# Cross-attention phase: the probability-times-value products and output evacuation regrouped from two head pairs to four, with a five-slot transposed-probability ring

A Trainium2 kernel in raw Bass, reviewed for correctness before it was run.

## The reference

~~~python
import numpy as np
import jax
import jax.numpy as jnp
def _softmax(x, axis=-1):
    return jax.nn.softmax(x, axis=axis)
def _gelu(x):
    return jax.nn.gelu(x, approximate=True)
def _silu(x):
    return jax.nn.silu(x)
def _sigmoid(x):
    return jax.nn.sigmoid(x)
def _layernorm(x, axis=-1, eps=1e-05):
    m = jnp.mean(x, axis=axis, keepdims=True)
    v = jnp.var(x, axis=axis, keepdims=True)
    return (x - m) / jnp.sqrt(v + eps)
def _scatter_add(tgt, idx, src, axis=0):
    return tgt.at[idx].add(src)
def _segment_sum(src, seg, n):
    return jax.ops.segment_sum(src, seg, n)
kernel_name = 'mk_perceiver_d1_seqx_r4_7771d5'
def setup_inputs(seed: int=0):
    np.random.seed(seed)
    _w = jnp.asarray
    def _rec_inputs():
        import jax
        import jax.numpy as jnp
        _rk = jax.random.key(seed)
        x = -0.000125 + 0.9999 * jax.random.normal(jax.random.fold_in(_rk, 1), (64, 64, 256), jnp.float32)
        _lenS = 64 - jax.random.randint(jax.random.fold_in(_rk, 7), (64,), 0, max(1, 64 // 4) + 1, jnp.int32)
        _lenS2 = 256 - jax.random.randint(jax.random.fold_in(_rk, 8), (64,), 0, max(1, 256 // 4) + 1, jnp.int32)
        _ctx_768P = jax.random.normal(jax.random.fold_in(_rk, 11), (64, 16, 192), jnp.float32)
        _ctx_768c = jax.random.dirichlet(jax.random.fold_in(_rk, 511), 0.3 * jnp.ones((16,), jnp.float32), (64, 256))
        _ctx_768t = jnp.einsum('bsk,bkd->bsd', _ctx_768c, _ctx_768P)
        _ctx_768t = _ctx_768t * jax.lax.rsqrt(jnp.mean(jnp.square(_ctx_768t)) + 1e-12) * 0.953939
        ctx_768 = 0.00272024 + 0.999456 * (_ctx_768t + 0.3 * jax.random.normal(jax.random.fold_in(_rk, 611), (64, 256, 192), jnp.float32))
        return (x, ctx_768)
    x, ctx_768 = _rec_inputs()
    def _L0_xattn_setup():
        import jax, jax.numpy as jnp
        import numpy as np
        HEADS = 16
        DIM_HEAD = 64
        SCALE = DIM_HEAD ** (-0.5)
        QUERY_DIM = 256
        CONTEXT_DIM = 192
        INNER_DIM = HEADS * DIM_HEAD
        key = jax.random.key(seed)
        ks = jax.random.split(key, 7)
        B, Nq, Nk = (8, 1024, 77)
        x = jax.random.normal(ks[0], (B, Nq, QUERY_DIM), dtype=jnp.float32)
        context = jax.random.normal(ks[1], (B, Nk, CONTEXT_DIM), dtype=jnp.float32)
        Wq = jax.random.normal(ks[2], (QUERY_DIM, INNER_DIM), dtype=jnp.float32) * QUERY_DIM ** (-0.5)
        Wk = jax.random.normal(ks[3], (CONTEXT_DIM, INNER_DIM), dtype=jnp.float32) * CONTEXT_DIM ** (-0.5)
        Wv = jax.random.normal(ks[4], (CONTEXT_DIM, INNER_DIM), dtype=jnp.float32) * CONTEXT_DIM ** (-0.5)
        Wo = jax.random.normal(ks[5], (INNER_DIM, QUERY_DIM), dtype=jnp.float32) * INNER_DIM ** (-0.5)
        bo = jnp.zeros((QUERY_DIM,), dtype=jnp.float32)
        return {'x': x, 'context': context, 'Wq': Wq, 'Wk': Wk, 'Wv': Wv, 'Wo': Wo, 'bo': bo}
    _L0_xattn_all = _L0_xattn_setup()
    _L0_xattn_in = {k: v for k, v in _L0_xattn_all.items() if k in ('Wq', 'Wk', 'Wv', 'Wo', 'bo')}
    del _L0_xattn_all
    def _L0_attn_setup():
        import jax, jax.numpy as jnp
        import numpy as np
        N_HEADS = 16
        HEAD_DIM = 64
        HIDDEN = 256
        key = jax.random.key(seed)
        kx, kq, kk, kv, ko = jax.random.split(key, 5)
        B, S = (1, 1024)
        lim = float(np.sqrt(6.0 / (HIDDEN + N_HEADS * HEAD_DIM)))
        x = jax.random.normal(kx, (B, S, HIDDEN), dtype=jnp.float32)
        wq = jax.random.uniform(kq, (N_HEADS * HEAD_DIM, HIDDEN), jnp.float32, -lim, lim)
        wk = jax.random.uniform(kk, (N_HEADS * HEAD_DIM, HIDDEN), jnp.float32, -lim, lim)
        wv = jax.random.uniform(kv, (N_HEADS * HEAD_DIM, HIDDEN), jnp.float32, -lim, lim)
        wo = jax.random.uniform(ko, (HIDDEN, N_HEADS * HEAD_DIM), jnp.float32, -lim, lim)
        return {'x': x, 'wq': wq, 'wk': wk, 'wv': wv, 'wo': wo}
    _L0_attn_all = _L0_attn_setup()
    _L0_attn_in = {k: v for k, v in _L0_attn_all.items() if k in ('wq', 'wk', 'wv', 'wo')}
    del _L0_attn_all
    def _L0_ffn_setup():
        import jax, jax.numpy as jnp
        import numpy as np
        TOP_K = 2
        key = jax.random.key(seed)
        k1, k2, k3, k4, k5 = jax.random.split(key, 5)
        B, S, D, F, E = (2, 256, 256, 512, 8)
        return {'x': jax.random.normal(k1, (B, S, D), dtype=jnp.float32), 'router_kernel_DE': jax.random.normal(k2, (D, E), dtype=jnp.float32) * 0.02, 'kernel_gating_EDF': jax.random.normal(k3, (E, D, F), dtype=jnp.float32) * 0.02, 'kernel_up_EDF': jax.random.normal(k4, (E, D, F), dtype=jnp.float32) * 0.02, 'kernel_down_EFD': jax.random.normal(k5, (E, F, D), dtype=jnp.float32) * 0.02}
    _L0_ffn_all = _L0_ffn_setup()
    _L0_ffn_in = {k: v for k, v in _L0_ffn_all.items() if k in ('router_kernel_DE', 'kernel_gating_EDF', 'kernel_up_EDF', 'kernel_down_EFD')}
    del _L0_ffn_all
    return {'x': x, 'ctx_768': ctx_768, 'L0_xattn_Wq': _L0_xattn_in['Wq'], 'L0_xattn_Wk': _L0_xattn_in['Wk'], 'L0_xattn_Wv': _L0_xattn_in['Wv'], 'L0_xattn_Wo': _L0_xattn_in['Wo'], 'L0_xattn_bo': _L0_xattn_in['bo'], 'L0_attn_wq': _L0_attn_in['wq'], 'L0_attn_wk': _L0_attn_in['wk'], 'L0_attn_wv': _L0_attn_in['wv'], 'L0_attn_wo': _L0_attn_in['wo'], 'L0_ffn_router_kernel_DE': _L0_ffn_in['router_kernel_DE'], 'L0_ffn_kernel_gating_EDF': _L0_ffn_in['kernel_gating_EDF'], 'L0_ffn_kernel_up_EDF': _L0_ffn_in['kernel_up_EDF'], 'L0_ffn_kernel_down_EFD': _L0_ffn_in['kernel_down_EFD']}
def reference(x, ctx_768, L0_xattn_Wq, L0_xattn_Wk, L0_xattn_Wv, L0_xattn_Wo, L0_xattn_bo, L0_attn_wq, L0_attn_wk, L0_attn_wv, L0_attn_wo, L0_ffn_router_kernel_DE, L0_ffn_kernel_gating_EDF, L0_ffn_kernel_up_EDF, L0_ffn_kernel_down_EFD):
    import jax
    import jax.numpy as jnp
    def _L0_xattn_ref(x, context, Wq, Wk, Wv, Wo, bo):
        import jax, jax.numpy as jnp
        import numpy as np
        HEADS = 16
        DIM_HEAD = 64
        SCALE = DIM_HEAD ** (-0.5)
        QUERY_DIM = 256
        CONTEXT_DIM = 192
        INNER_DIM = HEADS * DIM_HEAD
        B, Nq, _ = x.shape
        Nk = context.shape[1]
        q = x @ Wq
        k = context @ Wk
        v = context @ Wv
        q = q.reshape(B, Nq, HEADS, DIM_HEAD).transpose(0, 2, 1, 3)
        k = k.reshape(B, Nk, HEADS, DIM_HEAD).transpose(0, 2, 1, 3)
        v = v.reshape(B, Nk, HEADS, DIM_HEAD).transpose(0, 2, 1, 3)
        sim = jnp.einsum('bhid,bhjd->bhij', q, k) * SCALE
        attn = jax.nn.softmax(sim, axis=-1)
        out = jnp.einsum('bhij,bhjd->bhid', attn, v)
        out = out.transpose(0, 2, 1, 3).reshape(B, Nq, INNER_DIM)
        return out @ Wo + bo
    def _L0_attn_ref(x, wq, wk, wv, wo):
        import jax, jax.numpy as jnp
        import numpy as np
        N_HEADS = 16
        HEAD_DIM = 64
        HIDDEN = 256
        B, S, _ = x.shape
        scale = HEAD_DIM ** (-0.5)
        def proj(w):
            return jnp.einsum('bsh,eh->bse', x, w).reshape(B, S, N_HEADS, HEAD_DIM).transpose(0, 2, 1, 3)
        q, k, v = (proj(wq), proj(wk), proj(wv))
        scores = jnp.einsum('bhqd,bhkd->bhqk', q, k) * scale
        causal = jnp.tril(jnp.ones((S, S), dtype=bool))
        scores = jnp.where(causal, scores, -jnp.inf)
        probs = jax.nn.softmax(scores, axis=-1)
        out = jnp.einsum('bhqk,bhkd->bhqd', probs, v)
        out = out.transpose(0, 2, 1, 3).reshape(B, S, N_HEADS * HEAD_DIM)
        return jnp.einsum('bse,he->bsh', out, wo)
    def _L0_ffn_ref(x, router_kernel_DE, kernel_gating_EDF, kernel_up_EDF, kernel_down_EFD):
        import jax, jax.numpy as jnp
        import numpy as np
        TOP_K = 2
        E = router_kernel_DE.shape[-1]
        x = x.astype(jnp.float32)
        logits_BSE = jnp.einsum('BSD,DE->BSE', x, router_kernel_DE)
        probs_BSE = jax.nn.softmax(logits_BSE.astype(jnp.float32), axis=-1)
        weights_BSK, indices_BSK = jax.lax.top_k(probs_BSE, TOP_K)
        norm_weights_BSK = jax.nn.softmax(weights_BSK, axis=-1)
        one_hot_BSKE = jax.nn.one_hot(indices_BSK, num_classes=E, dtype=x.dtype)
        full_weights_BSE = jnp.sum(one_hot_BSKE * norm_weights_BSK[..., None], axis=2)
        gating_BSEF = jnp.einsum('BSD,EDF->BSEF', x, kernel_gating_EDF)
        act_BSEF = jax.nn.silu(gating_BSEF)
        up_BSEF = jnp.einsum('BSD,EDF->BSEF', x, kernel_up_EDF)
        fuse_BSEF = act_BSEF * up_BSEF
        down_BSED = jnp.einsum('BSEF,EFD->BSED', fuse_BSEF, kernel_down_EFD)
        out_BSD = jnp.einsum('BSED,BSE->BSD', down_BSED, full_weights_BSE)
        return out_BSD.astype(jnp.float32)
    x = x + _L0_xattn_ref(_layernorm(x, axis=-1), ctx_768, L0_xattn_Wq, L0_xattn_Wk, L0_xattn_Wv, L0_xattn_Wo, L0_xattn_bo)
    x = x + _L0_attn_ref(_layernorm(x, axis=-1), L0_attn_wq, L0_attn_wk, L0_attn_wv, L0_attn_wo)
    x = x + _L0_ffn_ref(_layernorm(x, axis=-1), L0_ffn_router_kernel_DE, L0_ffn_kernel_gating_EDF, L0_ffn_kernel_up_EDF, L0_ffn_kernel_down_EFD)
    return x
_drawn_inputs = setup_inputs
def setup_inputs(seed=0):
    import zlib
    import numpy as np
    out = dict(_drawn_inputs(seed))
    spreads = {'L0_xattn_bo': (0.0, 0.1)}
    factors = {'L0_ffn_router_kernel_DE': 4.71,
     'L0_ffn_kernel_gating_EDF': 4.11,
     'L0_ffn_kernel_up_EDF': 4.085,
     'L0_ffn_kernel_down_EFD': 4.076}
    for name, (base, spread) in spreads.items():
        noise = np.random.default_rng([zlib.crc32(name.encode()), seed]).standard_normal(out[name].shape)
        drawn = base * np.exp(spread * noise) if base else spread * noise
        out[name] = jnp.asarray(drawn.astype(out[name].dtype))
    for name, factor in factors.items():
        out[name] = (out[name] * factor).astype(out[name].dtype)
    return out
~~~

## The kernel before

This version passed the check below.

Parts that the change does not touch are left out, as marked.

~~~python
from contextlib import ExitStack
import concourse.bass as bass
from concourse import mybir
ALU = mybir.AluOpType
ACT = mybir.ActivationFunctionType
AX_X = mybir.AxisListType.X
F32 = mybir.dt.float32
F32R = mybir.dt.float32r
P = 128
HEAD = 64
MIN_TILES = 5
EPS = 1e-5
MASKED = -1e30
DMA = 16
def wait(eng, sem, value):
    if isinstance(value, int) and value <= 0:
        return
    eng.wait_ge(sem, value)
def f32(ap):
    return ap.bitcast(F32)
def split_hi_act(nc, hi, src, scale=None):
    if scale is None:
        return nc.scalar.copy(hi, src)
    return nc.scalar.mul(hi, src, scale)
def round_pool(nc, hi, src, zero):
    return nc.gpsimd.tensor_tensor(hi, src, zero[:].to_broadcast(list(src.shape)), ALU.add)
def split_lo_dve(nc, lo, src, hi, scale=None):
    if scale is None:
        return nc.vector.tensor_tensor(lo, src, f32(hi), ALU.subtract)
# ... lines 30 to 37 left out
def layer_kernel(nc, x, ctx_t, wq, wk, wv, wo, bo, sq, sk, sv, so, router, w_gate, w_up, w_down, out):
    NTOK, D = x.shape
    TILES = NTOK // P
    DC = D // P
    _, C, TJ = ctx_t.shape
    J = TJ // 2
    REM = C - P
    E = wq.shape[1]
    PAIRS = E // P
    GROUPS = TILES // 2
    STEPS = TILES * PAIRS
    EXPERTS, _, F = w_gate.shape
    FC = F // P
    HALF = 512
    SCALE = HEAD ** -0.5
    assert REM == HEAD and DC == 2 and PAIRS == 8 and HALF == 2 * J and E == 2 * HALF
    with ExitStack() as root:
        def sem(name):
            return root.enter_context(nc.semaphore(name))
        def sbuf(stack, name, shape, dt=F32):
            return stack.enter_context(nc.sbuf_tensor(name, shape, dt))
        def psum(stack, name, shape=(P, HALF)):
            return stack.enter_context(nc.psum_tensor(name, list(shape), F32))
# ... lines 61 to 63 left out
        class Weights:
# ... lines 65 to 71 left out
            def split_hi(self, act, n):
                dmas, stage, hi, lo = self.jobs[n]
                act.wait_ge(self.loaded[n], DMA * len(dmas))
                split_hi_act(nc, hi, stage).then_inc(self.his, 1)
            def split_lo(self, dve, n):
                dmas, stage, hi, lo = self.jobs[n]
                dve.wait_ge(self.his, n + 1)
                split_lo_dve(nc, lo, stage, hi).then_inc(self.los, 1)
            def wait_split(self, eng, jobs):
                eng.wait_ge(self.los, jobs)
# ... lines 82 to 100 left out
        def ln_stats(dve, ln, g):
            wait(dve, ln["s_xn"], 2 * g)
            for u in range(2):
                nc.vector.bn_stats(ln["stats"][:, u, :], ln["rows"](g, u)).then_inc(ln["s_stats"], 1)
            wait(dve, ln["s_gate"], g)
            dve.wait_ge(ln["s_stats"], 2 * g + 2)
            nc.vector.memset(ln["gate"][:], 0.0).then_inc(ln["s_gate"], 1)
            for u in range(2):
                nc.vector.bn_aggr(ln["mv"][:, u, :], ln["stats"][:, u, :]).then_inc(ln["s_mv"], 1)
            dve.wait_ge(ln["s_mv"], 2 * g + 2)
            nc.vector.tensor_scalar(ln["veps"][:], ln["mv"][:, :, 1], EPS, None, ALU.add).then_inc(ln["s_veps"], 1)
        def ln_rstd(pool, ln, g):
            pool.wait_ge(ln["s_veps"], g + 1)
# ... lines 114 to 120 left out
        MAX_TILES = 2 * TILES + 1 + (EXPERTS - 2) * MIN_TILES
        SLOT_TILES = MAX_TILES + 1
        ROW = D + EXPERTS
        acc = nc.dram_tensor("acc", (NTOK + P, D), F32, kind="Internal").ap()
        xn_dram = nc.dram_tensor("xn", (NTOK + P, ROW), F32, kind="Internal").ap()
        x_mid = nc.dram_tensor("x_mid", (NTOK, D), F32, kind="Internal").ap()
# ... lines 127 to 131 left out
        CONSTS = 4
# ... lines 133 to 140 left out
        with ExitStack() as ph:
            SLOTS = 3
            x_ring = sbuf(ph, "x_ring", [P, SLOTS, 2, D])
            bo_b = sbuf(ph, "bo_b", [P, D])
            wq_hi, wq_lo = pair_of(ph, "wq", DC * E)
            wkt_hi, wkt_lo = pair_of(ph, "wkt", 2 * PAIRS * 2 * P)
            wv_hi, wv_lo = pair_of(ph, "wv", E)
            wv_rem = sbuf(ph, "wv_rem", [P, E], F32R)
            wo_hi, wo_lo = pair_of(ph, "wo", PAIRS * D)
            ctx_raw = sbuf(ph, "ctx_raw", [P, 2, 2, HALF])
            cx_hi = sbuf(ph, "cx_hi", [P, 2, HALF], F32R)
            cx_lo = sbuf(ph, "cx_lo", [P, 2, HALF], F32R)
            cr_hi = sbuf(ph, "cr_hi", [P, 2, HALF], F32R)
            cr_lo = sbuf(ph, "cr_lo", [P, 2, HALF], F32R)
            q_sb = sbuf(ph, "q_sb", [P, 2, 2, 2 * P], F32R)
            qk_hi = sbuf(ph, "qk_hi", [P, PAIRS, 2, 4, 2, HEAD], F32R)
            qk_lo = sbuf(ph, "qk_lo", [P, PAIRS, 4, 2, HEAD], F32R)
            v_sb = sbuf(ph, "v_sb", [P, 4, E])
            p_sb = sbuf(ph, "p_sb", [P, 4, HALF])
            pt_sb = sbuf(ph, "pt_sb", [P, 4, HALF])
            ot_hi = sbuf(ph, "ot_hi", [P, PAIRS, P], F32R)
            ot_lo = sbuf(ph, "ot_lo", [P, PAIRS, P], F32R)
            xt_hi = sbuf(ph, "xt_hi", [P, DC, 2 * P], F32R)
            xt_lo = sbuf(ph, "xt_lo", [P, DC, 2 * P], F32R)
            nmax = sbuf(ph, "nmax", [P, 4, 2])
            rsum = sbuf(ph, "rsum", [P, 4, 2])
            rinv = sbuf(ph, "rinv", [P, 4, 2])
            ln = ln_buffers(ph, "x", lambda g, u: x_ring[:, g % SLOTS, u, :])
            flat = lambda a: a.rearrange("p k j -> p (k j)")
            p_flat, pt_flat = flat(p_sb[:]), flat(pt_sb[:])
            wk_stage = [v_sb[:, 2 * c:2 * c + 2, HALF:E] for c in range(2)]
            wo_stage = pt_flat
            wk_twice = flat(ctx_raw[:, 1]).rearrange("p (k c h r d) -> p k c h r d", k=2, c=2, h=2, r=2)
            weights = Weights("x", plain_jobs(wq, wq_hi, wq_lo, [pt_flat[:, i * E:(i + 1) * E] for i in range(2)])
                              + [([(p_flat[:, 0:E], wv[0:P, :])], p_flat[:, 0:E], wv_hi[:], wv_lo[:]),
# ... lines 176 to 178 left out
            Q_SPLIT, V_SPLIT, O_SPLIT = 2, 4, 6
            EARLY_WK, WARM = 5, 24
            ODD_PROJ, EVEN_PROJ = {0: 0, 1: 1, 2: 2, 4: 3, 6: 4}, {0: 5, 2: 6, 4: 7}
            ODD_UNIT = {(1, False): 0, (1, True): 1, (2, True): 2, (3, False): 3, (3, True): 4,
# ... lines 183 to 186 left out
            t_ps = psum(ph, "t_ps")
            o_ps = psum(ph, "o_ps")
            m_ps = psum(ph, "m_ps")
            y_ps = psum(ph, "y_ps")
            s_bo, s_next = sem("x_bo_loaded"), sem("x_second_loaded")
            s_more, s_kept = sem("x_more_loaded"), sem("x_kept")
            s_raw = [sem(f"x_ctx_loaded{i}") for i in range(2)]
            s_ctx, s_rem = sem("x_ctx_split"), sem("x_ctx_rem_split")
            s_wk, wk_dup, wk_mm, wk_hi_done, wk_done = sem("x_wk_loaded"), sem("x_wk_doubled"), sem("x_wk_mm"), sem("x_wk_hi"), sem("x_wk_split")
            qk_mm, qk_hi_done, qk_done = sem("x_qk_mm"), sem("x_qk_hi"), sem("x_qk_split")
            v_mm, v_done = sem("x_v_mm"), sem("x_v_copied")
            q_mm, q_hi_done, q_done = sem("x_q_mm"), sem("x_q_hi"), sem("x_q_split")
            xt_mm, xt_hi_done, xt_done = sem("x_xt_mm"), sem("x_xt_hi"), sem("x_xt_split")
            s_mm, max_done, exp_done = sem("x_s_mm"), sem("x_max"), sem("x_exp")
            rinv_done, norm_done = sem("x_rinv"), sem("x_norm")
            t_mm, t_done = sem("x_t_mm"), sem("x_t_copied")
            pv_mm, ot_hi_done, ot_done = sem("x_pv_mm"), sem("x_ot_hi"), sem("x_ot_split")
            y_mm, y_added, bo_added = sem("x_y_mm"), sem("x_y_added"), sem("x_bo_added")
            LAG_S, LAG_T, LAG_PV = 1, 3, 4
            def run_tiles(eng, tile):
                for u in range(2):
                    tile(u, u, first=(u == 0), last=False, look=True)
                with eng.Fori(1, GROUPS - 1) as g:
                    for u in range(2):
                        tile(2 * g + u, u, first=False, last=False, look=True)
                for u in range(2):
                    tile(TILES - 2 + u, u, first=False, last=(u == 1), look=False)
                tile(TILES, 0, first=False, last=False, look=False, drain=True)
            def wk_bank(pair):
                return s_ps[pair % 2] if pair < EARLY_WK else o_ps
            def projection(t, u, p, first, look, drain):
                if first:
                    return (p + 1, p + 1) if p + 1 < PAIRS else None
                if u == 1 and look and p in ODD_PROJ:
                    return PAIRS * (t // 2 + 1) + ODD_PROJ[p], ODD_PROJ[p]
# ... lines 222 to 285 left out
            def _(pool):
# ... lines 287 to 321 left out
                def double_wk(pair):
                    wait(pool, wk_mm, pair - 1)
                    for c in range(2):
                        cols = slice(pair % 4 * P, (pair % 4 + 1) * P)
                        heads = wk_stage[c][:, pair // 4, cols].rearrange("p (h d) -> p h d", h=2)
                        nc.gpsimd.tensor_copy(wk_twice[:, pair % 2, c],
                                              heads.unsqueeze(2).to_broadcast([P, 2, 2, HEAD])).then_inc(wk_dup, 1)
                ln_rstd(pool, ln, 0)
                pool.wait_ge(s_wk, 3 * DMA)
# ... lines 331 to 338 left out
            def _(pe):
# ... lines 340 to 369 left out
                def turn_wk(pair):
                    bank = wk_bank(pair)
                    wait(pe, wk_done, pair - 1)
                    pe.wait_ge(wk_dup, 2 * pair + 2)
                    for h in range(2):
# ... lines 375 to 393 left out
                def tile(t, u, first, last, look, drain=False):
                    for p in range(PAIRS):
# ... lines 396 to 399 left out
                        if first:
                            pe.wait_ge(wk_done, p + 1)
                            absorb(*early[:3], two_banks=True)
                        if first and p == 1:
# ... lines 404 to 421 left out
                            if p == 0:
                                pe.wait_ge(s_ctx, 3 * t + 3)
                                pe.wait_ge(s_rem, t + 1)
                            values(n, u, p)
                        if early is not None and not first:
                            absorb(*early[:3], two_banks=False)
                        if p == PAIRS - 1 and u == 0 and look:
                            turn_x(t // 2 + 1)
                        if (not first if p < LAG_T else cur):
                            pe.wait_ge(norm_done, n - 2)
                            wait(pe, t_done, n - 3)
                            for k in range(4):
                                mm = pe.transpose(t_ps[:, k * P:(k + 1) * P],
                                                  p_sb[:, (p - 3) % 4, k * P:(k + 1) * P], ident[:])
                            mm.then_inc(t_mm, 1)
                        if w == 1 and (not first if p < LAG_PV else cur):
                            pe.wait_ge(t_done, n - 3)
                            pe.wait_ge(v_done, PAIRS * t + (4 if p >= LAG_PV else 0))
                            wait(pe, ot_done, PAIRS // 2 * t + (p - 5) // 2 - 1)
                            if first and p == LAG_PV + 1:
                                pe.wait_ge(wk_done, PAIRS)
                            for q in ((p - 5) % PAIRS, (p - 4) % PAIRS):
                                for b in range(2):
                                    for j in range(2):
                                        k = 2 * b + j
                                        c = (4 * ((p - 5) // 2 % 2) + 2 * (q % 2) + b) * HEAD
                                        for h in range(2):
                                            mm = pe.matmul(o_ps[h * HEAD:(h + 1) * HEAD, c:c + HEAD],
                                                           v_sb[:, k, q * P + h * HEAD:q * P + (h + 1) * HEAD],
                                                           pt_sb[:, q % 4, k * P + h * HEAD:k * P + (h + 1) * HEAD],
                                                           start=(j == 0), stop=(j == 1))
                            mm.then_inc(pv_mm, 2)
                        if p == 4 and not first:
                            if isinstance(t, int) and t == 1:
                                weights.wait_split(pe, O_SPLIT)
                            pe.wait_ge(ot_done, PAIRS // 2 * t)
                            wait(pe, y_added, t - 1)
                            three_pass(pe, y_ps[:, 0:D], [
                                x for q in range(PAIRS) for x in hi_lo(
                                    ot_hi[:, q, :], ot_lo[:, q, :], wo_hi[:, q * D:(q + 1) * D],
                                    wo_lo[:, q * D:(q + 1) * D])]).then_inc(y_mm, 1)
                        if late is not None and not first:
                            absorb(*late[:3], two_banks=False)
                pe.wait_ge(s_const, CONSTS)
                for _ in range(WARM):
                    pe.matmul(y_ps[0:16, 0:16], ident[:, 0:16], ident[:, 0:16], start=True, stop=True)
                turn_x(0)
                for pair in range(EARLY_WK):
                    turn_wk(pair)
                weights.wait_split(pe, Q_SPLIT)
                pe.wait_ge(xt_done, 1)
                project_q(0, 0)
                run_tiles(pe, tile)
            def q_rows(h):
                return slice(h * HEAD, (h + 1) * HEAD)
            def four(a):
                return a.rearrange("p (t q) -> p t q", t=4)
            def o_half(p):
                c = (p - 5) // 2 % 2 * 2 * P
                return o_ps[:, c:c + 2 * P]
            def ot_part(ot, q):
                return ot[:, q - 1:q + 1, :].rearrange("p a t -> p (a t)")
            def wkt_part(wkt, pair):
                return wkt[:, pair * 4 * P:(pair + 1) * 4 * P]
            @block.scalar
            def _(act):
                def q_hi(m, pair):
                    act.wait_ge(q_mm, m + 1)
                    wait(act, qk_mm, 2 * (m - 1))
                    for h in range(2):
                        r = q_rows(h)
                        split_hi_act(nc, q_sb[r, pair % 2, h, :], m_ps[r, 0:2 * P], SCALE).then_inc(q_hi_done, 1)
                def absorbed_hi(m, pair, h, used, two_banks):
                    bank = y_ps if two_banks and h else qk_ps
                    act.wait_ge(qk_mm, 2 * m + h + 1)
                    wait(act, s_mm, used)
                    split_hi_act(nc, qk_hi[:, pair, :, :, h, :],
                                 bank[:].rearrange("p (c t q) -> p c t q", c=2, t=4)).then_inc(qk_hi_done, 1)
                def xt_hi_copy(g):
                    act.wait_ge(xt_mm, g + 1)
                    wait(act, q_mm, PAIRS * g)
                    split_hi_act(nc, xt_hi[:].rearrange("p d t -> p (d t)"), m_ps[:]).then_inc(xt_hi_done, 1)
                def keep_values(n, t, p):
                    act.wait_ge(v_mm, n + 1)
                    wait(act, pv_mm, PAIRS * t - (4 if p < 4 else 0))
                    nc.scalar.copy(v_sb[:, p % 4, p // 4 * HALF:(p // 4 + 1) * HALF], v_ps[:]).then_inc(v_done, 1)
                def wk_hi_copy(pair):
                    act.wait_ge(wk_mm, pair + 1)
                    split_hi_act(nc, wkt_part(wkt_hi, pair), wk_bank(pair)[:]).then_inc(wk_hi_done, 1)
                def tile(t, u, first, last, look, drain=False):
                    for p in range(PAIRS):
# ... lines 513 to 533 left out
                                ex = nc.scalar.activation(p_sb[:, k, b * J:(b + 1) * J], s_ps[1 - w][:, b * J:(b + 1) * J],
                                                          ACT.Exp, bias=nmax[:, k, b:b + 1], scale=1.0,
                                                          accum_out=rsum[:, k, b:b + 1])
                            ex.then_inc(exp_done, 1)
                        if first:
                            if 1 <= p < 3:
                                weights.split_hi(act, V_SPLIT + p - 1)
                            for k in ((p - 1, p) if p == PAIRS - 1 else (p - 1,) if p else ()):
                                keep_values(k, t, k)
                        elif cur:
                            keep_values(n, t, p)
                        if early is not None and not first:
                            absorbed_hi(*early, two_banks=False)
                        if p == PAIRS - 1 and u == 0 and look:
                            xt_hi_copy(t // 2 + 1)
                        if w == 1 and (not first if p < LAG_PV else cur):
                            act.wait_ge(pv_mm, n - 3)
                            if p >= LAG_PV:
                                wait(act, y_mm, t)
                            split_hi_act(nc, ot_part(ot_hi, (p - 4) % PAIRS), o_half(p)).then_inc(ot_hi_done, 1)
                xt_hi_copy(0)
                for pair in range(EARLY_WK):
                    wk_hi_copy(pair)
                for n in range(V_SPLIT):
                    weights.split_hi(act, n)
                q_hi(0, 0)
                run_tiles(act, tile)
            @block.vector
            def _(dve):
                def q_lo(m, pair):
                    dve.wait_ge(q_hi_done, 2 * m + 2)
                    for h in range(2):
                        r = q_rows(h)
                        lo = split_lo_dve(nc, q_sb[q_rows(1 - h), pair % 2, h, :], m_ps[r, 0:2 * P],
                                          q_sb[r, pair % 2, h, :], SCALE)
                    lo.then_inc(q_done, 1)
                def absorbed_lo(m, pair, h, two_banks):
# ... lines 571 to 573 left out
                    rest = qk_hi[REM:P, pair, 1, :, h, :]
                    split_lo_dve(nc, rest, four(bank[REM:P, 2 * P:4 * P]), rest).then_inc(qk_done, 1)
                def xt_lo_copy(g):
                    dve.wait_ge(xt_hi_done, g + 1)
                    split_lo_dve(nc, xt_lo[:].rearrange("p d t -> p (d t)"), m_ps[:],
                                 xt_hi[:].rearrange("p d t -> p (d t)")).then_inc(xt_done, 1)
                def wk_lo_copy(pair):
                    dve.wait_ge(wk_hi_done, pair + 1)
                    split_lo_dve(nc, wkt_part(wkt_lo, pair), wk_bank(pair)[:], wkt_part(wkt_hi, pair)).then_inc(wk_done, 1)
                def tile(t, u, first, last, look, drain=False):
                    for p in range(PAIRS):
# ... lines 585 to 591 left out
                        if (not first if p < LAG_S else cur):
                            dve.wait_ge(s_mm, n)
                            nc.vector.tensor_reduce(nmax[:, (p - 1) % 4, :], s_ps[1 - w][:].rearrange("p (b j) -> p b j", b=2),
                                                    AX_X, ALU.max, negate=True).then_inc(max_done, 1)
                        if behind is not None:
                            absorbed_lo(*behind[:3], two_banks=False)
                        if first:
                            absorbed_lo(*late[:3], two_banks=True)
                            if EARLY_WK + p < PAIRS:
                                wk_lo_copy(EARLY_WK + p)
                        if proj is not None:
                            q_lo(*proj)
                        if early is not None and not first:
                            absorbed_lo(*early[:3], two_banks=False)
                        if first and 1 <= p < 3:
                            weights.split_lo(dve, V_SPLIT + p - 1)
                        if p == PAIRS - 1 and u == 0 and look:
                            xt_lo_copy(t // 2 + 1)
                        if (not first if p < LAG_T else cur):
                            dve.wait_ge(t_mm, n - 2)
                            wait(dve, pv_mm, n - 6)
                            nc.vector.tensor_copy(pt_sb[:, (p - 3) % 4, :], t_ps[:]).then_inc(t_done, 1)
                        if (not first if p < LAG_S else cur):
                            dve.wait_ge(exp_done, n)
                            nc.vector.reciprocal(rinv[:, (p - 1) % 4, :], rsum[:, (p - 1) % 4, :]).then_inc(rinv_done, 1)
                        if w == 1 and (not first if p < LAG_PV else cur):
                            dve.wait_ge(ot_hi_done, PAIRS // 2 * t + (p - 3) // 2)
                            q = (p - 4) % PAIRS
                            split_lo_dve(nc, ot_part(ot_lo, q), o_half(p), ot_part(ot_hi, q)).then_inc(ot_done, 1)
                        if p == 5 and not first:
                            dve.wait_ge(y_mm, t)
                            row = x_ring[:, (t - 1) // 2 % SLOTS, 1 - u, :]
                            nc.vector.tensor_tensor(row, y_ps[:, 0:D], row, ALU.add).then_inc(y_added, 1)
                        if p == 6 and not last and not drain:
                            rem_lo(t + 1, 1 - u)
                        if p == (3 if first else 0) and u == 0 and look:
                            if first:
                                dve.wait_ge(s_next, DMA)
                            else:
                                dve.wait_ge(s_more, DMA * (t // 2))
                            ln_stats(dve, ln, t // 2 + 1)
                        if p == (5 if first else 2) and u == 0 and look:
                            wait(dve, xt_mm, t // 2 + 1)
                            ln_apply(dve, ln, t // 2 + 1)
                def rem_lo(t, u):
                    dve.wait_ge(s_ctx, 3 * t + 2)
                    split_lo_dve(nc, cr_lo[:, u, :], ctx_raw[:, u, 1, :], cr_hi[:, u, :]).then_inc(s_rem, 1)
                def split_wv_rem():
                    dve.wait_ge(weights.his, V_SPLIT)
                    split_lo_dve(nc, wv_rem[REM:P, :], p_flat[REM:P, E:2 * E], wv_rem[REM:P, :]).then_inc(weights.los, 1)
                dve.wait_ge(s_x, DMA)
                ln_stats(dve, ln, 0)
# ... lines 644 to 657 left out
        X_FIRST = 4
# ... lines 659 to 665 left out
        with ExitStack() as ph:
# ... lines 667 to 694 left out
            Q_SPLIT, K_SPLIT, V_SPLIT, O_SPLIT = 2, 4, 6, 8
# ... lines 696 to 710 left out
            LAG_S, LAG_EXP, LAG_NORM, LAG_T, LAG_PV = 1, 2, 3, 4, 5
# ... lines 712 to 738 left out
            def _(pool):
# ... lines 740 to 760 left out
                pool.wait_ge(s_mask, 3)
                nc.gpsimd.memset(mask[HEAD:P, :, 0:HEAD], MASKED).then_inc(s_mask, 1)
                pool.wait_ge(s_mask, 4)
                for g in range(2):
# ... lines 765 to 767 left out
            def _(pe):
# ... lines 769 to 776 left out
                def group(g, x, first, look, look2=False, drain=False):
                    for p in range(PAIRS):
# ... lines 779 to 803 left out
                        if (not first if p < LAG_T else cur):
                            pe.wait_ge(norm_done, n - 3)
                            wait(pe, t_done, n - 4)
                            for k in range(4):
                                mm = pe.transpose(t_ps[:, k * P:(k + 1) * P],
                                                  p_sb[:, (p - 4) % 4, k * P:(k + 1) * P], ident[:])
                            mm.then_inc(t_mm, 1)
                        if w == 0 and (not first if p < LAG_PV else cur):
                            pe.wait_ge(t_done, n - 4)
                            if p or not first:
                                wait(pe, v_done, 4 * g + (2 if p >= LAG_PV else -2 if p == 0 else 0))
                            wait(pe, ot_done, PAIRS // 2 * g + (p - 6) // 2)
                            for q in ((p - 6) % PAIRS, (p - 5) % PAIRS):
                                for u in range(2):
                                    for h in range(2):
                                        k, c = 2 * u + h, (2 * (q % 2) + u) * P
                                        mm = pe.matmul(o_ps[h * HEAD:(h + 1) * HEAD, c:c + P],
                                                       v_sb[:, u, q * P + h * HEAD:q * P + (h + 1) * HEAD],
                                                       pt_sb[:, q % 4, k * P:(k + 1) * P], start=True, stop=True)
                            mm.then_inc(pv_mm, 2)
                        if cur and w == 0:
                            half, u = p // 4, p // 2 % 2
# ... lines 826 to 831 left out
                            three_pass(pe, v_ps[:], [
                                o for d in range(DC) for o in hi_lo(
                                    xt_hi[:, x, d, rows], xt_lo[:, x, d, rows],
                                    wv_hi[:, d * E + half * HALF:d * E + (half + 1) * HALF],
                                    wv_lo[:, d * E + half * HALF:d * E + (half + 1) * HALF])]).then_inc(v_mm, 1)
                        if w == 1 and (cur if p > LAG_PV + 1 else not first):
                            r = (p - 7) % PAIRS // 2
                            if first:
                                weights.wait_split(pe, O_SPLIT)
                            pe.wait_ge(ot_done, PAIRS // 2 * g + (p - 7) // 2 + 1)
                            if r == 0:
                                wait(pe, y_added, g)
# ... lines 844 to 858 left out
            def _(act):
                def xt_hi_copy(g, x):
                    act.wait_ge(xt_mm, g + 1)
                    wait(act, v_mm, 4 * (g - 1))
                    split_hi_act(nc, xt_hi[:, x].rearrange("p d t -> p (d t)"), v_ps[:]).then_inc(xt_hi_done, 1)
                def group(g, x, first, look, look2=False, drain=False):
                    for p in range(PAIRS):
                        n = PAIRS * g + p
                        cur, w = not drain, p % 2
                        if cur:
                            act.wait_ge(qk_mm, n + 1)
                            wait(act, s_mm, n - 1)
                            split_hi_act(nc, qt_hi[:, w, :], qk_ps[w][:, 0:2 * P], SCALE).then_inc(qk_hi_done, 1)
                            for h in range(2):
                                src, dst = k_part(kbd_hi, w, h)
                                split_hi_act(nc, dst, src).then_inc(qk_hi_done, 1)
                        if (not first if p < LAG_EXP else cur):
                            act.wait_ge(max_done, n - 1)
# ... lines 877 to 893 left out
                        if cur and w == 0:
                            act.wait_ge(v_mm, 4 * g + p // 2 + 1)
                            wait(act, pv_mm, PAIRS * g - (4 if p < 4 else 0))
                            if first and p == 0:
                                weights.wait_split(act, V_SPLIT)
                            nc.scalar.copy(v_sb[:, p // 2 % 2, p // 4 * HALF:(p // 4 + 1) * HALF], v_ps[:]).then_inc(v_done, 1)
                        if w == 0 and (not first if p < LAG_PV else cur):
                            q = (p - 5) % PAIRS
                            act.wait_ge(pv_mm, n - 4)
                            if p >= LAG_PV:
                                wait(act, y_mm, g)
                            split_hi_act(nc, ot_hi[:, q - 1:q + 1, :].rearrange("p a t -> p (a t)"),
                                         o_ps[:]).then_inc(ot_hi_done, 1)
                xt_hi_copy(0, 0)
                for n in range(V_SPLIT):
# ... lines 909 to 912 left out
            def _(dve):
# ... lines 914 to 917 left out
                def group(g, x, first, look, look2=False, drain=False):
                    for p in range(PAIRS):
# ... lines 920 to 928 left out
                        if (not first if p < LAG_NORM else cur):
                            dve.wait_ge(exp_done, n - 2)
                            nc.vector.reciprocal(rinv[:, (p - 3) % 4, :], rsum[:, (p - 3) % 4, :]).then_inc(rinv_done, 1)
                        if (not first if p < LAG_T else cur):
                            dve.wait_ge(t_mm, n - 3)
                            wait(dve, pv_mm, n - 7)
                            nc.vector.tensor_copy(pt_sb[:, p % 4, :], t_ps[:]).then_inc(t_done, 1)
                        if (not first if p < LAG_S else cur):
                            dve.wait_ge(s_mm, n)
# ... lines 938 to 951 left out
                        if w == 0 and (not first if p < LAG_PV else cur):
                            q = (p - 5) % PAIRS
                            dve.wait_ge(ot_hi_done, PAIRS // 2 * g + (p - 4) // 2)
                            split_lo_dve(nc, ot_lo[:, q - 1:q + 1, :].rearrange("p a t -> p (a t)"), o_ps[:],
                                         ot_hi[:, q - 1:q + 1, :].rearrange("p a t -> p (a t)")).then_inc(ot_done, 1)
                        if p == 6 and not first:
                            dve.wait_ge(y_mm, g)
                            tiles = x_sb[:, bass.ds(2 * g - 2, 2), :].rearrange("p u d -> p (u d)")
                            nc.vector.tensor_tensor(tiles, y_ps[:], tiles, ALU.add).then_inc(y_added, 1)
                        if p == 7 and not first:
                            dve.wait_ge(y_added, g)
# ... lines 963 to 984 left out
def moe(nc, sem, sbuf, psum, xn_sb, xn_dram, s_xn_stored, ident, r_hi, r_lo, w_gate, w_up, w_down, acc,
        s_acc_stored, s_blank, SLOT_TILES, out):
    _, TILES, D = xn_sb.shape
    NTOK = TILES * P
    DC = D // P
    GROUPS = TILES // 2
    EXPERTS, _, F = w_gate.shape
    FC = F // P
    GU = DC * F
    TE = TILES * EXPERTS
    ROW = xn_dram.shape[1]
    MAX_TILES = SLOT_TILES - 1
    COLS = 2 * GU + FC * D
    PIECES = 3
    CUT = COLS // PIECES
    MIDDLE = TILES * P // 2
    F16 = mybir.dt.float16
    assert MIDDLE <= 2048 and P - 1 <= 2048 and SLOT_TILES <= 2048 and COLS == CUT * PIECES and MIN_TILES > PIECES + 1
    with ExitStack() as ph:
# ... lines 1004 to 1021 left out
        with ExitStack() as rt:
# ... lines 1023 to 1041 left out
            HOTS = 8
# ... lines 1043 to 1069 left out
            LOGIT_MINUS_MAX, SECOND_MINUS_FIRST, ASSIGNED = 2, 16, 18
# ... lines 1071 to 1144 left out
            def _(act):
                for i in range(GROUPS + 1):
                    if i < GROUPS:
                        act.wait_ge(xt_mm, i + 1)
                        wait(act, lt_mm, i - 1)
                        split_hi_act(nc, xt_hi[:, i % 2].rearrange("p d t -> p (d t)"), xt_ps[i % 2][:]).then_inc(xt_h, 1)
                    if i:
                        g = i - 1
# ... lines 1153 to 1160 left out
            def _(dve):
                V = nc.vector
# ... lines 1163 to 1254 left out
        with ExitStack() as ex:
# ... lines 1256 to 1302 left out
            def _(sp):
# ... lines 1304 to 1309 left out
                COPIES = 4
# ... lines 1311 to 1403 left out
            def _(act):
                def step(i):
                    act.wait_ge(xt_mm, i + 1)
                    wait(act, u_mm, i)
                    split_hi_act(nc, xt_hi[:], xt_ps[:, 0:D]).then_inc(xt_h, 1)
                    nc.scalar.copy(weight[:, bass.ds(i * EXPERTS, EXPERTS)], xs_sb[:, D:ROW]).then_inc(s_weight, 1)
                def rest(i):
# ... lines 1411 to 1413 left out
                def ht_hi_copy(i):
                    act.wait_ge(ht_mm, i + 1)
                    wait(act, y_mm, i)
                    split_hi_act(nc, ht_hi[:], ht_ps[:]).then_inc(ht_h, 1)
                def y_copy(i, e):
                    act.wait_ge(y_mm, i + 1)
# ... lines 1420 to 1422 left out
                def tile(i, before, e, e_before, piece):
# ... lines 1424 to 1426 left out
                    if piece is not None:
                        if piece == 0:
                            act.wait_ge(s_raw, 3 * DMA * (e + 2))
                        cut = slice(piece * CUT, (piece + 1) * CUT)
                        split_hi_act(nc, w_hi[:, (e + 1) % 2, cut], raw[:, cut]).then_inc(s_whi, 1)
                    y_copy(before, e_before)
                nc.scalar.activation(warm[:], zero[:], ACT.Silu).then_inc(s_warm, 1)
# ... lines 1434 to 1440 left out
            def _(dve):
                def move(i):
# ... lines 1443 to 1446 left out
                    wait(dve, xt_mm, i)
                    nc.vector.tensor_copy(xs_sb[:], xs_in[:, bass.ds(half * ROW, ROW)]).then_inc(s_moved, 1)
                def xt_lo_copy(i):
                    dve.wait_ge(xt_h, i + 1)
                    split_lo_dve(nc, xt_lo[:], xt_ps[:, 0:D], xt_hi[:]).then_inc(xt_l, 1)
                def product(i):
                    dve.wait_ge(u_mm, i + 1)
                    dve.wait_ge(silu_done, i + 1)
                    wait(dve, ht_mm, i)
                    nc.vector.tensor_tensor(h_sb[:], u_ps[:], silu_sb[:], ALU.mult).then_inc(h_done, 1)
                def ht_lo_copy(i):
                    dve.wait_ge(ht_h, i + 1)
                    split_lo_dve(nc, ht_lo[:], ht_ps[:], ht_hi[:]).then_inc(ht_l, 1)
                def tile(i, before, e, e_before, piece):
                    ht_lo_copy(before)
# ... lines 1462 to 1464 left out
                    if piece is not None:
                        dve.wait_ge(s_whi, PIECES * (e + 1) + piece + 1)
                        cut = slice(piece * CUT, (piece + 1) * CUT)
                        split_lo_dve(nc, w_lo[:, (e + 1) % 2, cut], raw[:, cut], w_hi[:, (e + 1) % 2, cut]).then_inc(s_wlo, 1)
                move(0)
                xt_lo_copy(0)
# ... lines 1471 to 1476 left out
def kernel(**inputs):
# ... lines 1478 to 1482 left out
    B, S, D = x.shape
    _, J, C = a["ctx_768"].shape
# ... lines 1485 to 1497 left out
    for name, arr in arrays.items():
        arr = np.ascontiguousarray(arr)
        feed["in_" + name] = arr
        args.append(nc.dram_tensor("in_" + name, arr.shape, mybir.dt.from_np(arr.dtype), kind="ExternalInput").ap())
    args.append(nc.dram_tensor("out_x", (B * S, D), F32, kind="ExternalOutput").ap())
# ... lines 1503 to 1506 left out
~~~

## The change

The cross-attention loop now multiplies probabilities by values twice per tile instead of four times. Each batch handles four head pairs and fills the whole `o_ps` bank, so ScalarE and VectorE each evacuate 512 columns in one instruction and per-instruction overhead falls. The transposed probabilities get a fifth slot and a slot table, so the next pair can be copied while a batch of four is still being read. The semaphore counts for `pv_mm`, `ot_hi_done` and `ot_done` are rescaled to the new cadence.

~~~diff
--- before.py
+++ after.py
@@ -156,9 +156,9 @@
             qk_hi = sbuf(ph, "qk_hi", [P, PAIRS, 2, 4, 2, HEAD], F32R)
             qk_lo = sbuf(ph, "qk_lo", [P, PAIRS, 4, 2, HEAD], F32R)
             v_sb = sbuf(ph, "v_sb", [P, 4, E])
             p_sb = sbuf(ph, "p_sb", [P, 4, HALF])
-            pt_sb = sbuf(ph, "pt_sb", [P, 4, HALF])
+            pt_sb = sbuf(ph, "pt_sb", [P, 5, HALF])
             ot_hi = sbuf(ph, "ot_hi", [P, PAIRS, P], F32R)
             ot_lo = sbuf(ph, "ot_lo", [P, PAIRS, P], F32R)
             xt_hi = sbuf(ph, "xt_hi", [P, DC, 2 * P], F32R)
             xt_lo = sbuf(ph, "xt_lo", [P, DC, 2 * P], F32R)
@@ -202,8 +202,9 @@
             t_mm, t_done = sem("x_t_mm"), sem("x_t_copied")
             pv_mm, ot_hi_done, ot_done = sem("x_pv_mm"), sem("x_ot_hi"), sem("x_ot_split")
             y_mm, y_added, bo_added = sem("x_y_mm"), sem("x_y_added"), sem("x_bo_added")
             LAG_S, LAG_T, LAG_PV = 1, 3, 4
+            PT_SLOT = (3, 0, 1, 2, 4, 0, 1, 2)
             def run_tiles(eng, tile):
                 for u in range(2):
                     tile(u, u, first=(u == 0), last=False, look=True)
                 with eng.Fori(1, GROUPS - 1) as g:
@@ -433,29 +434,27 @@
                             for k in range(4):
                                 mm = pe.transpose(t_ps[:, k * P:(k + 1) * P],
                                                   p_sb[:, (p - 3) % 4, k * P:(k + 1) * P], ident[:])
                             mm.then_inc(t_mm, 1)
-                        if w == 1 and (not first if p < LAG_PV else cur):
+                        if p % 4 == 3 and (not first if p < LAG_PV else cur):
                             pe.wait_ge(t_done, n - 3)
                             pe.wait_ge(v_done, PAIRS * t + (4 if p >= LAG_PV else 0))
-                            wait(pe, ot_done, PAIRS // 2 * t + (p - 5) // 2 - 1)
-                            if first and p == LAG_PV + 1:
-                                pe.wait_ge(wk_done, PAIRS)
-                            for q in ((p - 5) % PAIRS, (p - 4) % PAIRS):
+                            wait(pe, ot_done, 2 * t - (1 if p < LAG_PV else 0))
+                            for q in range((p + 1) % PAIRS, (p + 1) % PAIRS + 4):
                                 for b in range(2):
                                     for j in range(2):
                                         k = 2 * b + j
-                                        c = (4 * ((p - 5) // 2 % 2) + 2 * (q % 2) + b) * HEAD
+                                        c = (2 * (q % 4) + b) * HEAD
                                         for h in range(2):
                                             mm = pe.matmul(o_ps[h * HEAD:(h + 1) * HEAD, c:c + HEAD],
                                                            v_sb[:, k, q * P + h * HEAD:q * P + (h + 1) * HEAD],
-                                                           pt_sb[:, q % 4, k * P + h * HEAD:k * P + (h + 1) * HEAD],
+                                                           pt_sb[:, PT_SLOT[q], k * P + h * HEAD:k * P + (h + 1) * HEAD],
                                                            start=(j == 0), stop=(j == 1))
-                            mm.then_inc(pv_mm, 2)
+                            mm.then_inc(pv_mm, 4)
                         if p == 4 and not first:
                             if isinstance(t, int) and t == 1:
                                 weights.wait_split(pe, O_SPLIT)
-                            pe.wait_ge(ot_done, PAIRS // 2 * t)
+                            pe.wait_ge(ot_done, 2 * t)
                             wait(pe, y_added, t - 1)
                             three_pass(pe, y_ps[:, 0:D], [
                                 x for q in range(PAIRS) for x in hi_lo(
                                     ot_hi[:, q, :], ot_lo[:, q, :], wo_hi[:, q * D:(q + 1) * D],
@@ -475,13 +474,10 @@
             def q_rows(h):
                 return slice(h * HEAD, (h + 1) * HEAD)
             def four(a):
                 return a.rearrange("p (t q) -> p t q", t=4)
-            def o_half(p):
-                c = (p - 5) // 2 % 2 * 2 * P
-                return o_ps[:, c:c + 2 * P]
-            def ot_part(ot, q):
-                return ot[:, q - 1:q + 1, :].rearrange("p a t -> p (a t)")
+            def ot_part(ot, p):
+                return ot[:, (p + 1) % PAIRS:(p + 1) % PAIRS + 4, :].rearrange("p a t -> p (a t)")
             def wkt_part(wkt, pair):
                 return wkt[:, pair * 4 * P:(pair + 1) * 4 * P]
             @block.scalar
             def _(act):
@@ -545,13 +541,13 @@
                         if early is not None and not first:
                             absorbed_hi(*early, two_banks=False)
                         if p == PAIRS - 1 and u == 0 and look:
                             xt_hi_copy(t // 2 + 1)
-                        if w == 1 and (not first if p < LAG_PV else cur):
+                        if p % 4 == 3 and (not first if p < LAG_PV else cur):
                             act.wait_ge(pv_mm, n - 3)
                             if p >= LAG_PV:
                                 wait(act, y_mm, t)
-                            split_hi_act(nc, ot_part(ot_hi, (p - 4) % PAIRS), o_half(p)).then_inc(ot_hi_done, 1)
+                            split_hi_act(nc, ot_part(ot_hi, p), o_ps[:]).then_inc(ot_hi_done, 1)
                 xt_hi_copy(0)
                 for pair in range(EARLY_WK):
                     wk_hi_copy(pair)
                 for n in range(V_SPLIT):
@@ -608,17 +604,16 @@
                         if p == PAIRS - 1 and u == 0 and look:
                             xt_lo_copy(t // 2 + 1)
                         if (not first if p < LAG_T else cur):
                             dve.wait_ge(t_mm, n - 2)
-                            wait(dve, pv_mm, n - 6)
-                            nc.vector.tensor_copy(pt_sb[:, (p - 3) % 4, :], t_ps[:]).then_inc(t_done, 1)
+                            wait(dve, pv_mm, PAIRS * t - (0 if p >= LAG_PV else 4))
+                            nc.vector.tensor_copy(pt_sb[:, PT_SLOT[(p - 3) % PAIRS], :], t_ps[:]).then_inc(t_done, 1)
                         if (not first if p < LAG_S else cur):
                             dve.wait_ge(exp_done, n)
                             nc.vector.reciprocal(rinv[:, (p - 1) % 4, :], rsum[:, (p - 1) % 4, :]).then_inc(rinv_done, 1)
-                        if w == 1 and (not first if p < LAG_PV else cur):
-                            dve.wait_ge(ot_hi_done, PAIRS // 2 * t + (p - 3) // 2)
-                            q = (p - 4) % PAIRS
-                            split_lo_dve(nc, ot_part(ot_lo, q), o_half(p), ot_part(ot_hi, q)).then_inc(ot_done, 1)
+                        if p % 4 == 3 and (not first if p < LAG_PV else cur):
+                            dve.wait_ge(ot_hi_done, 2 * t + (1 if p >= LAG_PV else 0))
+                            split_lo_dve(nc, ot_part(ot_lo, p), o_ps[:], ot_part(ot_hi, p)).then_inc(ot_done, 1)
                         if p == 5 and not first:
                             dve.wait_ge(y_mm, t)
                             row = x_ring[:, (t - 1) // 2 % SLOTS, 1 - u, :]
                             nc.vector.tensor_tensor(row, y_ps[:, 0:D], row, ALU.add).then_inc(y_added, 1)
~~~

## The check

The check is the build for the chip, then a run in the instruction-level simulator with its race detector on. The run must end, and the outputs must be finite and agree with the reference within bounds. The ways it can end:

A. it passes
B. a data race: two accesses to the same memory (SBUF, PSUM or DRAM) that nothing orders, a PSUM bank conflict among them
C. a semaphore race: a wait that different increments can meet, or an increment or clear that is not ordered with a wait and can change what the wait sees
D. deadlock or hang: instructions wait on each other for ever, whether the build finds the cycle, the simulator stops, or the run times out
E. NaN or inf turns up in an output or on the way
F. wrong values: finite, but they differ from the reference by more than the check allows
G. a read of memory that was never written or still holds another tile's data, or an access out of bounds
H. the build refuses the kernel: no space, an operand or instruction that the hardware rules do not allow, or a check of the builder such as low-precision accumulation
I. the chip stops the program with an error

## The review, before the run

**`pv_mm` count.** PE issues a batch at p=3 and p=7, with +4 each. Tile 0 skips p=3 and the drain tile skips p=7. The count is therefore 8t after p=3 of tile t and 8t+4 after p=7. ScalarE's `act.wait_ge(pv_mm, n - 3)` asks for 8t and 8t+4, which match exactly. `keep_values` is unchanged. It overwrites v's first half at 8t-4 (pairs 0–3 of t-1 consumed) and the second half at 8t (pairs 4–7 consumed). Both are still right.

**Batch contents.** p=7 takes q=0..3 of tile t, and `t_done >= 8t+4` covers them. p=3 takes q=4..7 of tile t-1, and `t_done >= 8t` covers them. `v_done` asks for 8t+4 and 8t, the matching halves.

**`pt_sb` slots.** By step, the slots written are p=3→3, 4→0, 5→1, 6→2, 7→4, 0→0, 1→1, 2→2.
- The p=7 batch reads slots 3,0,1,2 while DVE writes 4. The p=3 batch reads 4,0,1,2 while DVE writes 3.
- Steps 0–3 overwrite slots last read by the previous tile's p=7 batch, and the wait is 8t-4.
- Steps 4–7 overwrite slots last read by this tile's p=3 batch, and the wait is 8t.
- In tile 0 the values are -4 and 0, so the waits are skipped on first use.

**`o_ps`.** Columns `(2 * (q % 4) + b) * HEAD` cover 0..511 once.
- `ot_done` is 2t-1 before the p=3 batch and 2t before the p=7 batch, exactly what PE waits for. The bank is therefore empty before each rewrite, which is stricter than the old half-bank overlap.
- Each j=0/j=1 accumulation pair closes before the next `start` on the same partitions.
- `o_ps` also holds W_k pairs 5–7 in tile 0. The dropped `wk_done, PAIRS` wait is replaced by `pe.wait_ge(wk_done, p + 1)`, which is 8 at p=7, ahead of the first batch.

**`ot_hi`/`ot_lo`.** `ot_part` gives 0:4 at p=7 and 4:8 at p=3, each 512 wide to match `o_ps[:]`. The projection at p=4 waits for `ot_done >= 2t`. ScalarE waits for `y_mm >= t` before p=7, and that also covers its next p=3 write. DVE follows through `ot_hi_done`, 2t+1 and 2t.

**Deadlock.** Every new wait points to an earlier step, or to the chain PE batch → ACT → DVE inside step 3 or 7. The y projection is one step later. No cycle was found. The drain tile copies pairs 5–7 at p=0..2, then runs its p=3 batch and p=4 projection.

**Staging alias.** `wo_stage = pt_flat` is split at p=1 and p=2 of tile 0, and the first pt copy now hits slot 3 at p=3 instead of p=6. The second wo job presumably reads slots 2–3. DVE runs its low split before that copy. The ScalarE read is ordered through `his`. The copy also waits for `t_mm >= 1`. PE issues those transposes after the pair-3 scores, which must wait for DVE's step-3 `absorbed_lo`, and that follows the split in the DVE queue. This is ordered.

**Symbolic waits.** `2 * t - 1` and `PAIRS * t - 0` have the same forms as existing waits.

**Least trusted: SBUF space.** The visible phase tensors now sum to 52504 fp32 per partition, 210016 bytes. The Trainium skill's SBUF page gives about 208 KiB usable, so about 2,800 bytes remain. An `xn` buffer would take about 2048, `ident` 512, and statistics and small constants perhaps 150. That fits with only about a hundred bytes over. One more 128-column constant in the omitted lines would break the build. Reusing slots rather than taking eight fits a budget that was counted.

The omitted staging lines must slice `wo_stage` explicitly, because it is now 2560 wide. Each job's source must match a 1024-column piece of `wo_hi`, so slicing is likely.

Numerics are unchanged: same products, same hi/lo split.

Chances: A 80, B 5, C 1, D 2, E 1, F 2, G 1, H 8, I 0.

Forecast: A

## The result

The version failed with a data race.

~~~text
RaceCondition: Single-core race (core 0)
WRITE(pt_sb) without proper synchronization with prior op READ(pt_sb) which is DVE instruction #47, but this WRITE is only synchronized with DVE instructions through #46.
Prior Instruction I-3757 : DVE TensorTensor wait:S[w_hi_x]>=6 out=[dt.float32r@wo_lo_set+1024:[[2048, 128], [1, 1024]]] in=[dt.float32@pt_sb_set+1024:[[2560, 128], [1, 1024]], dt.float32@wo_hi_set+1024:[[2048, 128], [1, 1024]]] op=AluOpType.subtract  update:S[w_lo_x]++1
Current Instruction I-3772 : DVE TensorCopy wait:S[x_t_mm]>=1 out=[dt.float32@pt_sb_set+1536:[[2560, 128], [1, 512]]] in=[dt.float32@t_ps_set:[[512, 128], [1, 512]]]  update:S[x_t_copied]++1
~~~

## The repair

A later version passed the same check. Against the failing version:

~~~diff
--- before.py
+++ after.py
@@ -600,18 +600,20 @@
                         if early is not None and not first:
                             absorbed_lo(*early[:3], two_banks=False)
                         if first and 1 <= p < 3:
                             weights.split_lo(dve, V_SPLIT + p - 1)
                         if p == PAIRS - 1 and u == 0 and look:
                             xt_lo_copy(t // 2 + 1)
                         if (not first if p < LAG_T else cur):
                             dve.wait_ge(t_mm, n - 2)
                             wait(dve, pv_mm, PAIRS * t - (0 if p >= LAG_PV else 4))
+                            if first and p == LAG_T:
+                                weights.wait_split(dve, O_SPLIT)
                             nc.vector.tensor_copy(pt_sb[:, PT_SLOT[(p - 3) % PAIRS], :], t_ps[:]).then_inc(t_done, 1)
                         if (not first if p < LAG_S else cur):
                             dve.wait_ge(exp_done, n)
                             nc.vector.reciprocal(rinv[:, (p - 1) % 4, :], rsum[:, (p - 1) % 4, :]).then_inc(rinv_done, 1)
                         if p % 4 == 3 and (not first if p < LAG_PV else cur):
                             dve.wait_ge(ot_hi_done, 2 * t + (1 if p >= LAG_PV else 0))
                             split_lo_dve(nc, ot_part(ot_lo, p), o_ps[:], ot_part(ot_hi, p)).then_inc(ot_done, 1)
                         if p == 5 and not first:
                             dve.wait_ge(y_mm, t)
~~~

## Why

**The lines.** In the cross-attention phase `wo_stage = pt_flat`, so `pt_sb`, which also stages raw `wq` for the first jobs, holds raw `wo` before it holds the transposed probabilities. In tile 0, VectorE runs `weights.split_lo(dve, V_SPLIT + p - 1)` at p=1 and p=2. At p=2 the job is 4+2-1 = 5, and `dve.wait_ge(self.his, n + 1)` waits for 6. That is the message's prior instruction, `wait:S[w_hi_x]>=6`. It reads `pt_sb_set+1024` for 1024 columns, which are slots 2 and 3.

The current instruction waits for `x_t_mm` >= 1. With `dve.wait_ge(t_mm, n - 2)` that is n=3, tile 0, p=3. It writes column 1536, slot 3, because `PT_SLOT[0]` is 3. Before the change, pair 0 went to slot 0 and slot 3 was first written at p=6. The table moved that write to one step after the staging read.

**Why nothing orders the two.** The split announces completion only through `los`. The visible VectorE code does not wait on `los` before the copy; the visible PE wait for `O_SPLIT` comes at t=1, p=4. The indirect paths stop just short:

- The transposes wait for `norm_done` >= 1. That needs the reciprocal of pair 0, which VectorE issues at p=1. This covers job 4 but not job 5.
- The reciprocal at p=2 follows the split, but it serves pair 1. Along this path it would take `norm_done` >= 2 to carry it.
- In VectorE's step 2 the visible call just before the split is `q_lo(*proj)`. If instructions are numbered consecutively, its last instruction is #46 and the split is #47. That fits "only synchronized with DVE instructions through #46": the known progress reaches the q split feeding pair 3 and ends one instruction too early.

The `wait(dve, pv_mm, ...)` before the copy gives PAIRS * 0 - 4 and is skipped. It would concern only earlier pt readers on PE anyway. Being later in VectorE's queue does not count as ordering for the checker.

**The repair.** At `first and p == LAG_T`, `weights.wait_split(dve, O_SPLIT)` makes VectorE wait for `los` >= 6. Job 5 supplies one of those increments from the very instruction named as the prior read. The wait therefore makes that read complete before slot 3 is overwritten. This is a real ordering edge, not a way of quieting the check, and the version with it passed. It cannot block itself, because the split stands earlier in the same queue and its remaining input comes from ScalarE's step-2 split. Later copies follow the wait in VectorE's queue, so one wait is enough.

The fifth slot, the batches of four, the `o_ps` layout and the rescaled `pv_mm`, `ot_hi_done` and `ot_done` waits are not what the detector named. The repair leaves them all as they were.

Another cure may be a table that gives pair 0 slot 4 and pair 4 slot 3, so that slot 3 is first written at p=7 (not run).

**Not settled.** The score matmuls, the normalization that increments `norm_done` and the waits inside `absorb` are not printed. Which wait brings the knowledge of #46 is therefore an inference. So is the reason the pair-3 scores do not carry more.

## On a chip

Nothing shown establishes harm on a chip. By the Trainium skill's Vector engine page and engine queue notes, VectorE is strictly first-in first-out, and one intervening VectorE op removed the stale results measured there; here a reciprocal, a reduction and further splits stand between the read and the overwrite. Those measurements concern a read after a write, while this is a write after a read, so safety is likely but not demonstrated.

## The review in hindsight

The review found the right place. Its "Staging alias" paragraph names slots 2–3, the second `wo` job and the write moved from p=6 to p=3, and then dismisses the hazard.

The step that went wrong is: "PE issues those transposes after the pair-3 scores, which must wait for DVE's step-3 `absorbed_lo`". The position and waits of those scores are not in the printed code, so the claim was assumed. The tool's "through #46" shows that no such later VectorE progress had reached the copy. "DVE runs its low split before that copy" gives queue order, not a completion.

The visible code already called for a different conclusion. The transposes' stated wait is `pe.wait_ge(norm_done, n - 2)`, which is 1 at p=3. It leads back to VectorE's reciprocal at p=1, before the split at p=2. The semaphore that certifies the split is `los`, and no visible line between the split and the copy waits on it. An ordering resting on unprinted lines should have stayed an open suspicion, with more than 5 on B.

SBUF space was called the least trusted place, but the build accepted the fifth slot. The new `pv_mm`, `o_ps` and `ot_done` counts were worked out correctly; the repair changes none of them.

## What to carry to other kernels

When a ring's slot order changes, recheck the first write to each slot against whatever used that memory earlier, such as weight staging, and not only against the ring's own steady-state readers. For each such reuse, name the semaphore the earlier reader increments and the wait that meets it. The race detector does not accept place in one engine's queue as that wait when both instructions run on VectorE. An indirect chain counts only up to the exact instruction whose increment it needs, so follow the number: here `norm_done` >= 1 reached back one step too far to cover the read.
